# Splitting the expert weights W1 and W2 into fp16 halves: the work is shared out anew between the scalar, vector and gpsimd engines, and the semaphores around it change

A Trainium2 kernel in raw Bass, reviewed for correctness before it was run.

## The reference

~~~python
import numpy as np
import jax
import jax.numpy as jnp
def _softmax(x, axis=-1):
    return jax.nn.softmax(x, axis=axis)
def _gelu(x):
    return jax.nn.gelu(x, approximate=True)
def _silu(x):
    return jax.nn.silu(x)
def _sigmoid(x):
    return jax.nn.sigmoid(x)
def _layernorm(x, axis=-1, eps=1e-05):
    m = jnp.mean(x, axis=axis, keepdims=True)
    v = jnp.var(x, axis=axis, keepdims=True)
    return (x - m) / jnp.sqrt(v + eps)
def _scatter_add(tgt, idx, src, axis=0):
    return tgt.at[idx].add(src)
def _segment_sum(src, seg, n):
    return jax.ops.segment_sum(src, seg, n)
kernel_name = 'mk_gnn_ffn_d1_gnn_r32_9d902d'
def setup_inputs(seed: int=0):
    np.random.seed(seed)
    _w = jnp.asarray
    def _rec_inputs():
        import jax
        import jax.numpy as jnp
        _gk = jax.random.key(seed)
        x = -0.0006008 + 1.001 * jax.random.normal(jax.random.fold_in(_gk, 1), (3125, 256), jnp.float32)
        src = jax.random.randint(jax.random.fold_in(_gk, 2), (50000,), 0, 3125, jnp.int32)
        dst = jnp.minimum((3125 * jax.random.uniform(jax.random.fold_in(_gk, 3), (50000,)) ** 2.0).astype(jnp.int32), 99999)
        _o = jnp.argsort(dst, stable=True)
        src = src[_o]
        dst = dst[_o]
        edge_attr_16 = 0.000130101 + 1.00012 * jax.random.normal(jax.random.fold_in(_gk, 11), (50000, 16), jnp.float32)
        return (x, src, dst, edge_attr_16)
    x, src, dst, edge_attr_16 = _rec_inputs()
    def _L0_gnn_setup():
        import jax, jax.numpy as jnp
        import numpy as np
        N, NODE_DIM, EDGE_DIM, HIDDEN, E = (10000, 256, 16, 512, 10000)
        key = jax.random.key(seed)
        ks = jax.random.split(key, 12)
        def lin(kw, kb, fan_in, fan_out):
            bound = 1.0 / np.sqrt(fan_in)
            W = jax.random.uniform(kw, (fan_in, fan_out), jnp.float32, -bound, bound)
            b = jax.random.uniform(kb, (fan_out,), jnp.float32, -bound, bound)
            return (W, b)
        node_features = jax.random.normal(ks[0], (N, NODE_DIM), jnp.float32)
        edge_index = jax.random.randint(ks[1], (2, E), 0, N, jnp.int32)
        edge_features = jax.random.normal(ks[2], (E, EDGE_DIM), jnp.float32)
        mW1, mb1 = lin(ks[3], ks[4], 2 * NODE_DIM + EDGE_DIM, HIDDEN)
        mW2, mb2 = lin(ks[5], ks[6], HIDDEN, NODE_DIM)
        uW1, ub1 = lin(ks[7], ks[8], 2 * NODE_DIM, HIDDEN)
        uW2, ub2 = lin(ks[9], ks[10], HIDDEN, NODE_DIM)
        return {'node_features': node_features, 'edge_index': edge_index, 'edge_features': edge_features, 'mW1': mW1, 'mb1': mb1, 'mW2': mW2, 'mb2': mb2, 'uW1': uW1, 'ub1': ub1, 'uW2': uW2, 'ub2': ub2}
    _L0_gnn_all = _L0_gnn_setup()
    _L0_gnn_in = {k: v for k, v in _L0_gnn_all.items() if k in ('mW1', 'mb1', 'mW2', 'mb2', 'uW1', 'ub1', 'uW2', 'ub2')}
    del _L0_gnn_all
    def _L0_ffn_setup():
        import jax, jax.numpy as jnp
        import numpy as np
        E = 8
        K = 2
        D = 256
        H = 512
        DOUT = 256
        EPS = 1e-05
        key = jax.random.key(seed)
        ks = jax.random.split(key, 9)
        s = 0.02
        return {'x': jax.random.normal(ks[0], (4, 256, D), jnp.float32), 'gamma': 1.0 + 0.05 * jax.random.normal(ks[1], (D,), jnp.float32), 'beta': 0.05 * jax.random.normal(ks[2], (D,), jnp.float32), 'Wr': 0.01 * jax.random.normal(ks[3], (D, E), jnp.float32), 'br': jnp.zeros((E,), jnp.float32), 'W1': s * jax.random.normal(ks[4], (E, D, H), jnp.float32), 'b1': s * jax.random.normal(ks[5], (E, H), jnp.float32), 'W2': s * jax.random.normal(ks[6], (E, H, DOUT), jnp.float32), 'b2': s * jax.random.normal(ks[7], (E, DOUT), jnp.float32)}
    _L0_ffn_all = _L0_ffn_setup()
    _L0_ffn_in = {k: v for k, v in _L0_ffn_all.items() if k in ('gamma', 'beta', 'Wr', 'br', 'W1', 'b1', 'W2', 'b2')}
    del _L0_ffn_all
    return {'x': x, 'src': src, 'dst': dst, 'edge_attr_16': edge_attr_16, 'L0_gnn_mW1': _L0_gnn_in['mW1'], 'L0_gnn_mb1': _L0_gnn_in['mb1'], 'L0_gnn_mW2': _L0_gnn_in['mW2'], 'L0_gnn_mb2': _L0_gnn_in['mb2'], 'L0_gnn_uW1': _L0_gnn_in['uW1'], 'L0_gnn_ub1': _L0_gnn_in['ub1'], 'L0_gnn_uW2': _L0_gnn_in['uW2'], 'L0_gnn_ub2': _L0_gnn_in['ub2'], 'L0_ffn_gamma': _L0_ffn_in['gamma'], 'L0_ffn_beta': _L0_ffn_in['beta'], 'L0_ffn_Wr': _L0_ffn_in['Wr'], 'L0_ffn_br': _L0_ffn_in['br'], 'L0_ffn_W1': _L0_ffn_in['W1'], 'L0_ffn_b1': _L0_ffn_in['b1'], 'L0_ffn_W2': _L0_ffn_in['W2'], 'L0_ffn_b2': _L0_ffn_in['b2']}
def reference(x, src, dst, edge_attr_16, L0_gnn_mW1, L0_gnn_mb1, L0_gnn_mW2, L0_gnn_mb2, L0_gnn_uW1, L0_gnn_ub1, L0_gnn_uW2, L0_gnn_ub2, L0_ffn_gamma, L0_ffn_beta, L0_ffn_Wr, L0_ffn_br, L0_ffn_W1, L0_ffn_b1, L0_ffn_W2, L0_ffn_b2):
    import jax
    import jax.numpy as jnp
    def _L0_gnn_ref(node_features, edge_index, edge_features, mW1, mb1, mW2, mb2, uW1, ub1, uW2, ub2):
        import jax, jax.numpy as jnp
        import numpy as np
        N, NODE_DIM, EDGE_DIM, HIDDEN, E = (10000, 256, 16, 512, 10000)
        i_idx = edge_index[0]
        j_idx = edge_index[1]
        node_i = node_features[i_idx]
        node_j = node_features[j_idx]
        msg_input = jnp.concatenate([node_i, node_j, edge_features], axis=-1)
        h = jax.nn.relu(msg_input @ mW1 + mb1)
        messages = h @ mW2 + mb2
        aggregated = jax.ops.segment_sum(messages, i_idx, num_segments=node_features.shape[0])
        update_input = jnp.concatenate([node_features, aggregated], axis=-1)
        u = jax.nn.relu(update_input @ uW1 + ub1)
        updated = u @ uW2 + ub2
        return node_features + updated
    def _L0_ffn_ref(x, gamma, beta, Wr, br, W1, b1, W2, b2):
        import jax, jax.numpy as jnp
        import numpy as np
        E = 8
        K = 2
        D = 256
        H = 512
        DOUT = 256
        EPS = 1e-05
        mu = jnp.mean(x, axis=-1, keepdims=True)
        var = jnp.mean(jnp.square(x - mu), axis=-1, keepdims=True)
        xn = (x - mu) * jax.lax.rsqrt(var + EPS) * gamma + beta
        logits = jnp.einsum('bsd,de->bse', xn, Wr) + br
        top_vals, top_idx = jax.lax.top_k(logits, K)
        w = jax.nn.softmax(top_vals, axis=-1)
        w_full = jnp.einsum('bsk,bske->bse', w, jax.nn.one_hot(top_idx, E, dtype=w.dtype))
        y = jnp.zeros(x.shape[:-1] + (DOUT,), x.dtype)
        for e in range(E):
            h = jax.nn.gelu(jnp.einsum('bsd,dh->bsh', xn, W1[e]) + b1[e], approximate=False)
            y_e = jnp.einsum('bsh,hd->bsd', h, W2[e]) + b2[e]
            y = y + y_e * w_full[..., e, None]
        return y
    edge_index = jnp.stack([src, dst])
    x = x + _L0_gnn_ref(_layernorm(x, axis=-1), edge_index, edge_attr_16, L0_gnn_mW1, L0_gnn_mb1, L0_gnn_mW2, L0_gnn_mb2, L0_gnn_uW1, L0_gnn_ub1, L0_gnn_uW2, L0_gnn_ub2)
    x = x + _L0_ffn_ref(_layernorm(x, axis=-1)[None], L0_ffn_gamma, L0_ffn_beta, L0_ffn_Wr, L0_ffn_br, L0_ffn_W1, L0_ffn_b1, L0_ffn_W2, L0_ffn_b2)[0]
    return x
_drawn_inputs = setup_inputs
def setup_inputs(seed=0):
    import zlib
    import numpy as np
    out = dict(_drawn_inputs(seed))
    spreads = {'L0_ffn_br': (0.0, 0.304)}
    factors = {'edge_attr_16': 4.384,
     'L0_gnn_mb1': 5.464,
     'L0_gnn_ub1': 8.0,
     'L0_gnn_ub2': 4.354,
     'L0_ffn_gamma': 8.0,
     'L0_ffn_beta': 8.0,
     'L0_ffn_Wr': 2.925,
     'L0_ffn_b1': 21.917,
     'L0_ffn_b2': 8.0}
    for name, (base, spread) in spreads.items():
        noise = np.random.default_rng([zlib.crc32(name.encode()), seed]).standard_normal(out[name].shape)
        drawn = base * np.exp(spread * noise) if base else spread * noise
        out[name] = jnp.asarray(drawn.astype(out[name].dtype))
    for name, factor in factors.items():
        out[name] = (out[name] * factor).astype(out[name].dtype)
    return out
~~~

## The kernel before

This version passed the check below.

Parts that the change does not touch are left out, as marked.

~~~python
from contextlib import ExitStack
import concourse.bass as bass
from concourse import mybir
def build_kernel(nc, x, src, dst, edge_attr, mW1, mb1, mW2, mb2, uW1, ub1, uW2, ub2,
                 gamma, beta, Wr, br, W1, b1, W2, b2, out):
    F32, F16, BF16, I32 = mybir.dt.float32, mybir.dt.float16, mybir.dt.bfloat16, mybir.dt.int32
    ALU = mybir.AluOpType
    ACT = mybir.ActivationFunctionType
    AX = mybir.AxisListType
    ds = bass.ds
    N, D = x.shape
    E, EA = edge_attr.shape
    H = mW2.shape[0]
    NX, DM, HE = W1.shape
    EPS = 1e-5
    W = -(-N // 128)
    NP = W * 128
    TAIL = N - (W - 1) * 128
    EP = 125
    EC = E // EP
    PAIRS = (E + W * 255) // 256
    NT = 2 * PAIRS
    CH = EC // W
    RW = EA + 2
    LEAD = 4
    EVEN = 2 * LEAD
    KE = 6 * EA
    NA = 2 * NP
    NTE = (NA + NX * 127) // 128
    AHEAD = 4
    RING = 8
    ROUNDS = NTE // RING + 1
    KD, KH = D // 128, H // 128
    WC = KD * H
    NO_NODE = 200.0
    assert KH * DM == WC and HE == H and NTE == 57 and D == DM
    assert EP * EC == E and CH * W == EC and NT % 8 == 0 and W % 2 == 1
    recs_d = nc.dram_tensor("recs_d", [128 * NT, RW], F32, kind="Internal").ap()
    z_d = nc.dram_tensor("z_d", [NP, D], F32, kind="Internal").ap()
    y_d = nc.dram_tensor("y_d", [NA + 128 * NTE, D], F32, kind="Internal").ap()
    q_d = nc.dram_tensor("q_d", [NP, 2 * H], F16, kind="Internal").ap()
    with ExitStack() as ctx:
        def sb(name, shape, dt=F32):
            return ctx.enter_context(nc.sbuf_tensor("sb_" + name, list(shape), dt))
        def sem(name):
            return ctx.enter_context(nc.semaphore(name))
# ... lines 47 to 111 left out
        HT = [t4([KH, H]), t4([KH, H])]
# ... lines 113 to 132 left out
        W2p = r_w[:, 4096:4096 + NX * WC].bitcast(F16).rearrange("p (e s k d) -> p e s k d", e=NX, s=2, k=KH)
        wstage = r_xt[:, 0:6 * WC].rearrange("p (r w) -> p r w", r=6)
        t5 = carve(r_w, 0)
        rt = t5([4, W, NX])
# ... lines 137 to 197 left out
        f_sc, finv = sc[:, 1:2], sc[:, 2:3]
        g_z, g_1, g_h, g_2 = (sx[:, n:n + 1] for n in range(4))
        un1, g_o, un2 = (sx[:, n:n + 1] for n in range(4, 7))
        ps = [ctx.enter_context(nc.psum_tensor(f"ps{i}", [128, 512], F32)) for i in range(8)]
# ... lines 202 to 236 left out
        s_hz = sem("sums_zeroed")
        e_rec = [sem(f"records_in{i}") for i in range(2)]
        e_oh = sem("tile_onehot_made")
        e_sp = sem("group_split")
        e_tr = sem("group_transposed")
        e_te = sem("group_evacuated")
        e_q = [sem(f"q_rows_in{i}") for i in range(8)]
        e_s = sem("tile_summed")
        e_h1 = sem("hidden_first_half")
        e_h2 = sem("hidden_second_half")
        e_agg = sem("tile_aggregated")
        e_acc = sem("pair_accumulated")
        u_w = sem("update_weights_loaded")
        u_st = sem("u_sum_staged")
        u_tr = sem("u_sum_transposed")
        u_ht = sem("u_sum_evacuated")
        u_ag = sem("u_agg_made")
        u_ae = sem("u_agg_evacuated")
        u_u = sem("u_hidden_made")
        u_ue = sem("u_hidden_evacuated")
        u_o = sem("u_out_made")
        u_x = sem("u_x_updated")
        z_out = sem("z_stored")
        n_w = [sem(f"norm_chunk_in{i}") for i in range(2)]
        n_f = sem("norm_chunk_squared")
        n_r = sem("norm_sums_reduced")
        n_t = sem("norm_totals_made")
        n_q = sem("norm_totals_copied")
        n_s = sem("norms_made")
        n_gb = sem("gamma_beta_loaded")
        z_u = sem("z_variances_made")
        z_sd = sem("z_deviations_made")
        z_st = sem("z_tile_staged")
        z_1 = sem("z_first_half")
        z_2 = sem("z_second_half")
        z_tr = sem("z_tile_transposed")
        z_te = sem("z_tile_evacuated")
        z_lg = sem("z_logits_made")
        z_le = sem("z_logits_evacuated")
        z_gap = sem("z_gap_made")
        z_ex = sem("z_gap_exp")
        r_cnt = sem("route_counts_made")
        r_tot = sem("route_totals_made")
        r_slot = sem("route_slots_made")
        r_hot = sem("route_onehots_made")
        r_put = sem("route_placed")
        r_inv = sem("route_inverted")
        x_at = sem("x_indices_made")
        r_et = sem("expert_table_made")
        w_in = [sem(f"w_chunk_in{i}") for i in range(6)]
        w_a = sem("w_first_half")
        w_b = sem("w_second_half")
        b_in = sem("b2_loaded")
        b_p = sem("b2_parts_made")
        b_r = sem("b2_parts_placed")
        x_in = [sem(f"x_rows_in{i}") for i in range(RING)]
        x_tr = sem("x_rows_transposed")
        x_te = sem("x_rows_evacuated")
        x_h = sem("x_hidden_made")
        x_g = sem("x_hidden_gelu")
        x_h1 = sem("x_hidden_first_half")
        x_h2 = sem("x_hidden_second_half")
        x_o = sem("x_out_made")
        x_y = sem("x_out_weighted")
        x_sc = [sem(f"x_out_scattered{i}") for i in range(RING)]
        y_ld = [sem(f"y_loaded{i}") for i in range(5)]
        y_ad = sem("y_added")
        s_gp, s_gs, s_gd, s_ga = (sem(f"gates_{n}") for n in ("gpsimd", "sync", "vector", "scalar"))
        s_out = sem("result_stored")
        block = ctx.enter_context(nc.Block())
        def sel(ap, k, n=1):
            return ap[:, k:k + n] if isinstance(k, int) else ap[:, ds(k, n)]
        def gate(eng, passed):
            eng.sem_inc(passed, 1)
        def paired(eng, count, body):
            body(0, 0)
            body(1, 1)
            with eng.Fori(1, count // 2) as i:
                body(2 * i, 0)
                body(2 * i + 1, 1)
            body(count - 1, (count - 1) % 2)
        def static_ge(k, n):
            return (not isinstance(k, int)) or k >= n
        FULL = N - TAIL
        x_full = x[0:FULL, :].rearrange("(w p) d -> p w d", p=128)
        rec_rows = recs_d.rearrange("(q t) r -> q (t r)", q=128)
        row = lambda a: a.rearrange("(o n) -> o n", o=1)
        NCH = W // 4
        CHUNKS = [(c * 4, 4) for c in range(NCH)] + ([(NCH * 4, W - NCH * 4)] if W % 4 else [])
# ... lines 326 to 329 left out
        def pair_chunks(eng, update_chunk):
            with eng.Fori(0, (NCH - 2) // 2) as i:
                update_chunk(2 * i + 1, 1, 4, 4, 4)
                update_chunk(2 * i + 2, 0, 4, 4, 4)
        def w_half(n, s):
            half = W1p[:, n, s] if n < NX else W2p[:, n - NX, s]
            return half.rearrange("p k h -> p (k h)")
# ... lines 337 to 350 left out
        def _(sp):
# ... lines 352 to 416 left out
            for n in range(2 * NX):
                if n >= 6:
                    sp.wait_ge(w_b, n - 5)
                mat = W1 if n < NX else W2
                view = mat[n % NX].rearrange("(k p) h -> p k h", p=128)
                sp.dma_start(wstage[:, n % 6, :].rearrange("p (k h) -> p k h", h=mat.shape[2]), view).then_inc(w_in[n % 6], 16)
                if n == 3:
                    store_z(16, W)
# ... lines 425 to 440 left out
        def _(pool):
# ... lines 442 to 445 left out
            g.memset(rec[:, :, :, :].rearrange("p a b c -> p (a b c)"), 0.0).then_inc(s_padm, 1)
            pool.wait_ge(s_padm, 2)
            g.memset(rec[:, :, :, EA + 1:EA + 2].rearrange("p a b c -> p (a b c)"), NO_NODE).then_inc(s_padm, 1)
            pool.wait_ge(s_padm, 3)
            per, left = 2 * CH, NT
            n_pad = 0
            while left:
                m = min(per, left)
                pool.dma_start(rec_rows[:, (NT - left) * RW:(NT - left + m) * RW],
                               rec.rearrange("p a b c -> p (a b c)")[:, 0:m * RW]).then_inc(s_pad, 16)
                left -= m
# ... lines 457 to 463 left out
            g.iota(riota[:, :], [[-1, NX]], base=NX, channel_multiplier=0, allow_small_or_imprecise_dtypes=True).then_inc(s_cst, 1)
            g.iota(tile_no[:, :], [[1, ROUNDS * RING]], base=0, channel_multiplier=0, allow_small_or_imprecise_dtypes=True).then_inc(s_cst, 1)
            pool.wait_ge(s_cst, 10)
            g.affine_select(out=ident[:, :], in_=ident[:, :], compare_op=ALU.not_equal, fill=1.0,
                            base=0, pattern=[[-1, 128]], channel_multiplier=1).then_inc(s_cst, 1)
            g.affine_select(out=before[:, :], in_=before[:, :], compare_op=ALU.is_ge, fill=1.0,
                            base=0, pattern=[[-1, 128]], channel_multiplier=1).then_inc(s_cst, 1)
            pool.wait_ge(s_cst, 12)
            g.tensor_copy(identb[:, :], ident[:, :]).then_inc(s_cst, 1)
            g.tensor_copy(identh[:, :], ident[:, :]).then_inc(s_cst, 1)
            g.memset(ones3[:, :], 1.0).then_inc(s_cst, 1)
            for k in range(2):
                g.iota(place[:, k, :], [[256, W]], base=k + 1, channel_multiplier=2).then_inc(s_cst, 1)
            g.iota(padm[:, :], [[128, NTE]], base=NA + 1, channel_multiplier=1, allow_small_or_imprecise_dtypes=True).then_inc(s_cst, 1)
            pool.wait_ge(s_pad, 16 * n_pad)
            def scatter(k, par):
                pool.wait_ge(s_chunk, k + 1)
                gate(pool, s_gp)
                for c in range(CH):
                    g.indirect_dma_start(recs_d, bass.IndirectOffsetOnAxis(ap=idx_s[0:EP, par, c:c + 1], axis=0),
                                         rec[0:EP, par, c, :], None).then_inc(s_sc[par], 16)
            scatter(0, 0)
            pool.wait_ge(s_mx, 5)
            g.partition_all_reduce(mxa[:, :], mx[:, :], 128, bass.bass_isa.ReduceOp.max).then_inc(s_all, 1)
            scatter(1, 1)
            with pool.Fori(1, W // 2) as i:
                scatter(2 * i, 0)
                scatter(2 * i + 1, 1)
            scatter(W - 1, (W - 1) % 2)
            for par in range(2):
                pool.wait_ge(s_qst[par], 16 * ((W + 1 - par) // 2))
            def gather(i):
                for j in range(8):
                    if j % 4 == 0:
                        pool.wait_ge(e_rec[j // 4], 16 * (i + 1))
                    if static_ge(i, 1):
                        pool.wait_ge(e_s, 8 * i + j - 7)
                    gate(pool, s_gp)
                    g.indirect_dma_start(qg[:, j, :], None, q_d, bass.IndirectOffsetOnAxis(
                        ap=recg[:, j // 4, j % 4, EA:EA + 1].bitcast(I32), axis=0)).then_inc(e_q[j], 16)
            gather(0)
            with pool.Fori(1, NT // 8) as i:
                gather(i)
            pool.wait_ge(z_out, 48)
            def gather_rows(T, j):
                pool.wait_ge(x_at, T + 1)
                gate(pool, s_gp)
                g.indirect_dma_start(zt[:, j, :], None, z_d, bass.IndirectOffsetOnAxis(
                    ap=at_ring[:, j, 0:1], axis=0)).then_inc(x_in[j], 16)
            def experts_io(T, i, j):
                if not (isinstance(T, int) and T + AHEAD >= NTE):
                    gather_rows(T + AHEAD, (j + AHEAD) % RING)
                pool.wait_ge(x_y, T + 1)
                gate(pool, s_gp)
                g.indirect_dma_start(y_d, bass.IndirectOffsetOnAxis(ap=at_ring[:, j, 1:2], axis=0),
                                     yo[:, j, :], None).then_inc(x_sc[j], 16)
            for T in range(AHEAD):
                gather_rows(T, T)
            ring(pool, experts_io)
        @block.scalar
        def _(act):
            a = nc.scalar
            act.wait_ge(s_sqr, 1)
            act.wait_ge(s_cst, 10)
            a.activation(stat[:, 2, :], mv1[:, :, 1], ACT.Sqrt, bias=epsc[:, :], scale=1.0).then_inc(s_sd, 1)
            def node_tile(k, par):
                act.wait_ge(s_tp, k + 1)
                if static_ge(k, 1):
                    act.wait_ge(s_pq, 2 * k)
                a.activation(xTst.rearrange("p k n -> p (k n)"), ps[0][:, 0:D], ACT.Copy).then_inc(s_xT, 1)
                dst_t = xnT[:, :, k * 128:(k + 1) * 128] if isinstance(k, int) else xnT[:, :, ds(k * 128, 128)]
                a.activation(dst_t, ps[0][:, 0:D].rearrange("p (k n) -> p k n", k=KD), ACT.Copy).then_inc(s_xT, 1)
                act.wait_ge(s_pq, 2 * k + 1)
                pd = P12[:, k, 0, :] if isinstance(k, int) else P12[:, ds(k, 1), 0, :].rearrange("p a h -> p (a h)")
                a.activation(pd, ps[1][:, :], ACT.Copy).then_inc(s_pq1, 1)
                act.wait_ge(s_pq, 2 * k + 2)
                if static_ge(k, 2):
                    act.wait_ge(s_qst[par], 8 * k if par == 0 else 8 * k - 8)
                a.activation(qst[:, par, 0:H], ps[2][:, :], ACT.Copy).then_inc(s_pq1, 1)
            act.wait_ge(s_c6, 96)
            paired(act, W, node_tile)
            for n in range(2 * NX):
                act.wait_ge(n_w[n % 2], 16 * (n // 2 + 1))
                a.activation(wst[:, n % 2, :], wst[:, n % 2, :], ACT.Square, accum_out=fro[:, n:n + 1]).then_inc(n_f, 1)
            act.wait_ge(s_wp, 64)
            act.wait_ge(n_f, 2 * NX)
            a.activation(wst[:, 0, 0:NX * KH], b1c[:, :, :].rearrange("p a b -> p (a b)"), ACT.Square,
# ... lines 551 to 557 left out
            def evac(par):
                a.activation(trs[:, par, :], ps[7][:, :].bitcast(BF16), ACT.Copy).then_inc(e_te, 1)
            def edge_body(i, last=False):
                for j in range(8):
# ... lines 562 to 580 left out
            def update_chunk(c, par, n, nxt, prv):
                for m in range(KD):
                    act.wait_ge(u_ag, 2 * c + m + 1)
                    if static_ge(c, 1) and m == 0:
                        act.wait_ge(u_u, 4 * c)
                    a.activation(aggT[:, m, 0:n * 128], ps[1 + m][:, 0:n * 128], ACT.Copy).then_inc(u_ae, 1)
                if prv:
                    act.wait_ge(z_u, c)
                    a.activation(zr[:, 1, 0:prv], zr[:, 0, 0:prv], ACT.Sqrt).then_inc(z_sd, 1)
                for m in range(KH):
                    if m < nxt:
                        evacuate_sums(4 * c + 4 + m, m, 1 - par)
                    act.wait_ge(u_u, 4 * c + m + 1)
                    if m == 0 and static_ge(c, 1):
                        act.wait_ge(u_o, 4 * c)
                    a.activation(uT[:, m, 0:n * 128], ps[3 + m % 2][:, 0:n * 128], ACT.Relu,
                                 bias=ub1c[:, m:m + 1]).then_inc(u_ue, 1)
                for j in range(prv):
                    z_tile(4 * c - 4 + j, j)
            def evacuate_sums(t, j, par):
                act.wait_ge(u_tr, t + 1)
                gate(act, s_ga)
                cols = slice(j * 128, (j + 1) * 128)
                src_b = ps[0][:, :].rearrange("p (k n) -> p k n", k=KH)
                a.activation(HT[par][:, :, cols], src_b, ACT.Copy).then_inc(u_ht, 1)
            def z_tile(t, j):
                act.wait_ge(z_st, t + 1)
                zd = z16[:, t, 0:D] if isinstance(t, int) else z16[:, ds(t, 1), 0:D].rearrange("p a d -> p (a d)")
                a.activation(zd, zst[:, j % 2, :], ACT.Copy, scale=g_z).then_inc(z_1, 1)
                act.wait_ge(z_tr, t + 1)
                if static_ge(t, 1):
                    act.wait_ge(z_lg, t + 1)
                a.activation(zTst.rearrange("p k n -> p (k n)"), ps[7][:, 0:D], ACT.Copy).then_inc(z_te, 1)
                act.wait_ge(z_lg, t + 2)
                ld = lg[:, t, :] if isinstance(t, int) else lg[:, ds(t, 1), :].rearrange("p a d -> p (a d)")
                a.activation(ld, ps[7][:, D:D + NX], ACT.Copy).then_inc(z_le, 1)
            act.sem_inc(z_le, 1)
            for j in range(4):
                evacuate_sums(j, j, 0)
            update_chunk(0, 0, 4, 4, 0)
            pair_chunks(act, update_chunk)
            update_chunk(NCH - 1, (NCH - 1) % 2, 4, 1, 4)
            update_chunk(NCH, NCH % 2, 1, 0, 4)
            act.wait_ge(z_u, NCH + 1)
            a.activation(zr[:, 1, 0:1], zr[:, 0, 0:1], ACT.Sqrt).then_inc(z_sd, 1)
            z_tile(4 * NCH, 0)
            act.wait_ge(z_gap, 1)
            a.activation(rs[:, 3, :], rs[:, 2, :], ACT.Exp).then_inc(z_ex, 1)
            for n in range(2 * NX):
                act.wait_ge(w_in[n % 6], 16 * (n // 6 + 1))
                if n == NX:
                    act.wait_ge(r_slot, 1)
                a.activation(w_half(n, 0), wstage[:, n % 6, :], ACT.Copy, scale=g_1 if n < NX else g_2).then_inc(w_a, 1)
            round_now = [None]
            def gelu(T, i, j):
                if j == 0:
                    round_now[0] = round_experts(a, i)
                e = tile_expert(round_now[0], j)
                act.wait_ge(x_h, T + 1)
                if static_ge(T, 2):
                    act.wait_ge(x_h2, T - 1)
                for m in range(KH):
                    ins = a.activation(h32[:, j % 2, m * 128:(m + 1) * 128], ps[2 + j % 2][:, m * 128:(m + 1) * 128],
                                       ACT.Gelu, bias=b1c[:, ds(e, 1), m:m + 1].rearrange("p a b -> p (a b)"), scale=un1)
                ins.then_inc(x_g, 1)
            ring(act, gelu)
        @block.vector
        def _(dve):
            v = nc.vector
            made = [0]
            def own(instruction, also=None):
                instruction.then_inc(dv, 1)
                made[0] += 1
                dve.wait_ge(dv, made[0])
            def small(n):
                return sq_rows[:, n * W:(n + 1) * W]
            tmp_i = r_p[0:EP, 10000:10000 + EC].bitcast(I32)
            tmp_f = r_p[0:EP, 10400:10400 + EC]
            tmp2_i = r_p[0:EP, 10800:10800 + EC].bitcast(I32)
            tmp2_f = r_p[0:EP, 11200:11200 + EC]
            dve.wait_ge(s_src, 16)
            dve.wait_ge(s_cst, 2)
            own(v.tensor_scalar(tmp_i, src_i, 7, None, ALU.logical_shift_right))
            own(v.tensor_scalar(tmp2_i, src_i, 127, None, ALU.bitwise_and))
            own(v.tensor_copy(hi_b[0:EP, :], tmp_i))
            own(v.tensor_copy(lo_b[0:EP, :], tmp2_i))
            m3 = mask[0:EP]
            s3 = scan[0:EP]
            own(v.tensor_tensor(m3, hi_b[0:EP, :].unsqueeze(1).broadcast_to([EP, W, EC]),
                                iota_w[0:EP, :].unsqueeze(2).broadcast_to([EP, W, EC]), ALU.is_equal))
            mflat = m3.rearrange("p b c -> p (b c)")
            own(v.tensor_tensor_scan(s3.rearrange("p b c -> p (b c)"), mflat, mflat, 0.0, ALU.add, ALU.max))
            ends, cnt = small(0)[0:EP, :], small(1)[0:EP, :]
            own(v.tensor_copy(ends, s3[:, :, EC - 1]))
            own(v.tensor_copy(cnt[:, 0:1], ends[:, 0:1]))
            v.tensor_tensor(cnt[:, 1:W], ends[:, 1:W], ends[:, 0:W - 1], ALU.subtract).then_inc(s_cnt, 1)
            dve.wait_ge(s_cnt, 1)
            dve.wait_ge(s_tot, 1)
# ... lines 679 to 682 left out
            own(v.tensor_tensor_scan(small(3), small(2), small(2), 0.0, ALU.add, ALU.max))
            own(v.tensor_tensor(small(4), small(3), small(2), ALU.subtract))
            off = small(5)[0:EP, :]
            own(v.scalar_tensor_tensor(off, small(4)[0:EP, :], 256.0, pre, ALU.mult, ALU.add))
            own(v.tensor_tensor(off, off, ends, ALU.subtract))
            own(v.scalar_tensor_tensor(off, off, -1.0, cnt, ALU.add, ALU.add))
            OWN = 8
# ... lines 690 to 758 left out
            own(v.tensor_copy(cpart[0], cdup[:, :]))
            own(v.tensor_tensor(cdup[:, :], cdup[:, :], cpart[0], ALU.subtract))
            own(v.tensor_copy(cpart[1], cdup[:, :]))
            v.tensor_tensor(cpart[2], cdup[:, :], cpart[1], ALU.subtract).then_inc(s_sp, 1)
            chunk(2, 0, own)
            dve.wait_ge(s_x, 32)
# ... lines 765 to 785 left out
            def node(k, own_k):
# ... lines 787 to 790 left out
                mk, rk = (stat[:, n, k:k + 1] if isinstance(k, int) else stat[:, n, ds(k, 1)] for n in (0, 3))
                v.tensor_scalar(xstage, xk, mk, rk, ALU.subtract, ALU.mult).then_inc(s_xst, 1)
                dve.wait_ge(s_xst, k + 1)
                own_k(v.tensor_tensor(xk, xk, xstage, ALU.add))
                own_k(v.tensor_tensor(xk, xk, ub2b, ALU.add))
            def seconds(k, par):
                pd1 = P12[:, k, 0, :] if isinstance(k, int) else P12[:, ds(k, 1), 0, :].rearrange("p a h -> p (a h)")
                pd2 = P12[:, k, 1, :] if isinstance(k, int) else P12[:, ds(k, 1), 1, :].rearrange("p a h -> p (a h)")
                dve.wait_ge(s_pq1, 2 * k + 1)
                v.tensor_tensor(pd2, ps[1][:, :], pd1, ALU.subtract).then_inc(s_pq2, 1)
                dve.wait_ge(s_pq1, 2 * k + 2)
                v.tensor_tensor(qst[:, par, H:2 * H], ps[2][:, :], qst[:, par, 0:H], ALU.subtract).then_inc(s_pq2, 1)
            for c in range(LEAD, EVEN):
                node(2 * (c - LEAD), own)
# ... lines 805 to 839 left out
            def split(g, q):
# ... lines 841 to 850 left out
                if q == 1:
                    v.tensor_copy(block(1), block(0))
                    v.tensor_copy(block(2), block(0))
                    v.tensor_tensor(rest, raw, block(0), ALU.subtract).then_inc(e_sp, 1)
                if q == 2:
                    v.tensor_copy(block(3), rest).then_inc(e_sp, 1)
                if q == 3:
                    v.tensor_copy(block(4), block(3))
                    v.tensor_tensor(block(5), rest, block(3), ALU.subtract).then_inc(e_sp, 1)
            g_par = [0]
            def accumulate(p):
# ... lines 862 to 865 left out
            def edge_body(i, last=False):
                for j in range(8):
# ... lines 868 to 876 left out
                    v.scalar_tensor_tensor(h2[:, j % 4, :], ps[j % 4][:, :], 0.0, h1[:, j % 4, :],
                                           ALU.max, ALU.subtract).then_inc(e_h2, 1)
                    if j % 2 == 0 and (static_ge(i, 1) or j >= 4):
                        p = 4 * i + j // 2 - 2
# ... lines 881 to 908 left out
            dve.wait_ge(e_acc, PAIRS)
            def scale(out_f, bound, inverse=None):
                own(v.tensor_scalar(sxi[:, 0:1], bound.bitcast(I32), 23, None, ALU.logical_shift_right))
                own(v.tensor_scalar(sxi[:, 1:2], sxi[:, 0:1], 90.0, 190.0, ALU.max, ALU.min))
# ... lines 913 to 924 left out
            def update_results(c, n, prv, own_c):
# ... lines 926 to 933 left out
                def stage(j):
# ... lines 935 to 940 left out
                    zj = zst[:, j % 2, :]
                    own_c(v.scalar_tensor_tensor(zj, x_t(tz), mv[:, j, 0:1], gam, ALU.subtract, ALU.mult))
                    v.scalar_tensor_tensor(zj, zj, zr[:, 2, j:j + 1], bet, ALU.mult, ALU.add).then_inc(z_st, 1)
                for j in range(min(2, prv)):
                    stage(j)
                for j in range(max(n, prv)):
# ... lines 947 to 955 left out
                    if j < prv:
# ... lines 957 to 959 left out
                        a2 = z16[:, tz, D:2 * D] if isinstance(tz, int) else z16[:, ds(tz, 1), D:2 * D].rearrange("p a d -> p (a d)")
                        v.scalar_tensor_tensor(a2, zst[:, j % 2, :], g_z, a1, ALU.mult, ALU.subtract).then_inc(z_2, 1)
                    if j + 2 < prv:
                        stage(j + 2)
                if n:
                    v.tensor_scalar(zr[:, 0, 0:n], mv[:, 0:n, 1], 1.0 + EPS, EPS * EPS, ALU.mult, ALU.add).then_inc(z_u, 1)
            OWNC = 5 + 4 + 2 * 4
# ... lines 967 to 986 left out
            own(v.scalar_tensor_tensor(sx[:, 10:11], sx[:, 8:9], float(D) ** 0.5, sx[:, 9:10], ALU.mult, ALU.add))
            scale(g_z, sx[:, 10:11])
            scale(g_1, frs[:, 0:1])
            scale(g_2, frs[:, 1:2])
            own(v.tensor_tensor(sx[:, 11:12], sx[:, 8:9], sx[:, 9:10], ALU.add))
            own(v.scalar_tensor_tensor(sx[:, 11:12], sx[:, 11:12], float(D) ** 0.5, frs[:, 0:1], ALU.mult, ALU.mult))
            own(v.tensor_tensor(sx[:, 11:12], sx[:, 11:12], frs[:, 2:3], ALU.add))
            scale(g_h, sx[:, 11:12])
            own(v.tensor_tensor(sx[:, 12:13], g_z, g_1, ALU.mult))
            own(v.tensor_tensor(g_o, g_h, g_2, ALU.mult))
            own(v.reciprocal(un1, sx[:, 12:13]))
            own(v.reciprocal(un2, g_o))
            update_chunk(0, 0, 4, 4, 0)
            dve.sem_inc(z_2, 1)
            loop_base = made[0]
            pair_chunks(dve, update_chunk)
# ... lines 1003 to 1022 left out
            pick(rt[:, 3], rs[:, 1, :], rt[:, 1], rt[:, 2], rs[:, 7, :])
            v.tensor_tensor(rs[:, 2, :], rs[:, 1, :], rs[:, 0, :], ALU.subtract).then_inc(z_gap, 1)
            for k in range(2):
                own(v.tensor_copy(m2[:, :, k * W:(k + 1) * W], rt[:, k].rearrange("p w e -> p e w")))
# ... lines 1027 to 1029 left out
            own(v.tensor_copy(pr[:, 1, 0:1], pr[:, 0, 0:1]))
            v.tensor_tensor(pr[:, 1, 1:NX], pr[:, 0, 1:NX], pr[:, 0, 0:NX - 1], ALU.subtract).then_inc(r_cnt, 1)
            dve.wait_ge(z_ex, 1)
            own(v.tensor_scalar(rs[:, 4, :], rs[:, 3, :], 1.0, None, ALU.add))
# ... lines 1034 to 1039 left out
            own(v.tensor_tensor_scan(pr[:, 3, :], pr[:, 2, :], pr[:, 2, :], 0.0, ALU.add, ALU.max))
            own(v.tensor_tensor(pr[:, 4, :], pr[:, 3, :], pr[:, 2, :], ALU.subtract))
            own(v.scalar_tensor_tensor(pr[:, 5, :], pr[:, 4, :], 128.0, ps[6][:, 32:32 + NX], ALU.mult, ALU.add))
            own(v.tensor_tensor(pr[:, 5, :], pr[:, 5, :], pr[:, 0, :], ALU.subtract))
            own(v.scalar_tensor_tensor(pr[:, 5, :], pr[:, 5, :], -1.0, pr[:, 1, :], ALU.add, ALU.add))
            own(v.tensor_tensor(s2, s2, pr[:, 5, :].unsqueeze(2).broadcast_to([128, NX, 2 * W]), ALU.add))
            own(v.tensor_tensor(s2, s2, m2, ALU.mult))
            own(v.tensor_reduce(slot_f, s2.rearrange("p e a -> p a e"), AX.X, ALU.add))
            own(v.tensor_copy(slot_i[:, :], slot_f))
            v.tensor_copy(place_f, place[:, :, :].rearrange("p k w -> p (k w)"))
            own(v.tensor_scalar(low_i[:, :], slot_i[:, :], 127, None, ALU.bitwise_and))
            own(v.tensor_scalar(slot_i[:, :], slot_i[:, :], 7, None, ALU.logical_shift_right))
            v.tensor_copy(part_f[:, 0, :], low_i[:, :])
            own(v.tensor_copy(part_f[:, 1, :], slot_i[:, :]))
            for n in range(2 * W):
                if n >= 4:
                    dve.wait_ge(r_put, n - 3)
                v.tensor_scalar(row_hot[:, n % 4, :], iota[:, :], part_f[:, 0, n:n + 1], None, ALU.is_equal)
                v.tensor_scalar(tile_val[:, n % 4, 0:NTE], tile_no[:, 0:NTE], part_f[:, 1, n:n + 1], place_f[:, n:n + 1],
                                ALU.is_equal, ALU.mult)
                v.tensor_scalar(tile_val[:, n % 4, NTE:2 * NTE], tile_no[:, 0:NTE], part_f[:, 1, n:n + 1],
                                rs[:, 5 + n // W, n % W:n % W + 1], ALU.is_equal, ALU.mult).then_inc(r_hot, 1)
            dve.wait_ge(r_put, 2 * W)
            found = ps[7][:, 0:NTE]
            own(v.scalar_tensor_tensor(pad_of, found, 0.5, padm[:, :], ALU.is_lt, ALU.mult))
            v.scalar_tensor_tensor(at_tile[:, :, 1], found, -1.0, pad_of, ALU.add, ALU.add)
            own(v.tensor_scalar(bare, found, -1.0, 0.0, ALU.add, ALU.max))
            own(v.tensor_scalar(at_tile[:, :, 0], bare, 1, None, ALU.logical_shift_right))
            own(v.tensor_copy(weight[:, :], ps[7][:, NTE:2 * NTE]))
            def indices(T, i, j):
                if static_ge(i, 1):
                    dve.wait_ge(x_sc[j], 16 * i)
                v.tensor_copy(at_ring[:, j, :], at_tile[:, T, :]).then_inc(x_at, 1) if isinstance(T, int) else \
                    v.tensor_scalar(at_ring[:, j, :], at_tile[:, ds(T, 1), :].rearrange("p a b -> p (a b)"), 0, None,
                                    ALU.add).then_inc(x_at, 1)
            for T in range(AHEAD):
                indices(T, 0, T)
            own(v.memset(etab[:, :], 0.0))
            for e in range(NX - 1):
                own(v.scalar_tensor_tensor(etab[:, :], tile_no[:, :], pr[:, 3, e:e + 1], etab[:, :], ALU.is_ge, ALU.add))
            assert NX == RING == 8
            by_round = etab[:, :].rearrange("p (i j) -> p i j", j=RING)
            own(v.tensor_copy(ep[:, :], by_round[:, :, 0]))
            for j in range(1, RING):
                own(v.scalar_tensor_tensor(ep[:, :], by_round[:, :, j], float(NX ** j), ep[:, :], ALU.mult, ALU.add))
            v.tensor_copy(ep_i[:, :], ep[:, :]).then_inc(r_et, 1)
            dve.sem_inc(r_slot, 1)
            dve.wait_ge(r_et, 1)
            for n in range(2 * NX):
                dve.wait_ge(w_a, n + 1)
                v.scalar_tensor_tensor(w_half(n, 1), wstage[:, n % 6, :], g_1 if n < NX else g_2, w_half(n, 0),
                                       ALU.mult, ALU.subtract).then_inc(w_b, 1)
            dve.wait_ge(b_in, 16)
            own(v.tensor_scalar(b2s[0:NX, :], b2s[0:NX, :], g_o[0:NX, :], None, ALU.mult))
            own(v.tensor_copy(b2p[0][0:NX, :], b2s[0:NX, :]))
            own(v.tensor_tensor(b2s[0:NX, :], b2s[0:NX, :], b2p[0][0:NX, :], ALU.subtract))
            own(v.tensor_copy(b2p[1][0:NX, :], b2s[0:NX, :]))
            v.tensor_tensor(b2p[2][0:NX, :], b2s[0:NX, :], b2p[1][0:NX, :], ALU.subtract).then_inc(b_p, 1)
            def rows_T(T, j):
                dve.wait_ge(x_tr, T + 1)
                if static_ge(T, 2):
                    dve.wait_ge(x_h, T - 1)
                v.tensor_copy(zT[:, j % 2].rearrange("p a b -> p (a b)"),
                              ps[j % 2][:, 0:D].bitcast(F16)).then_inc(x_te, 1)
            def split_and_weigh(T, i, j):
                if not (isinstance(T, int) and T + AHEAD >= NTE):
                    indices(T + AHEAD, i + (j + AHEAD) // RING, (j + AHEAD) % RING)
                if not (isinstance(T, int) and T + 2 >= NTE):
                    rows_T(T + 2, j)
                dve.wait_ge(x_g, T + 1)
                if static_ge(T, 2):
                    dve.wait_ge(x_o, T - 1)
                one, two = (hp[:, j % 2, s * KH:(s + 1) * KH].rearrange("p a b -> p (a b)") for s in range(2))
                v.tensor_scalar(one, h32[:, j % 2, :], g_h, None, ALU.mult).then_inc(x_h1, 1)
                dve.wait_ge(x_h1, T + 1)
                v.scalar_tensor_tensor(two, h32[:, j % 2, :], g_h, one, ALU.mult, ALU.subtract).then_inc(x_h2, 1)
                if static_ge(T, 1):
                    weigh(T - 1, i if j else i - 1, (j - 1) % RING)
            def weigh(T, i, j):
                dve.wait_ge(x_o, T + 1)
                if static_ge(T, RING) and static_ge(i, 1):
                    dve.wait_ge(x_sc[j], 16 * i)
                v.tensor_scalar(yo[:, j, :], ps[4 + j % 2][:, 0:D], weight[:, T:T + 1] if isinstance(T, int) else weight[:, ds(T, 1)], un2,
                                ALU.mult, ALU.mult).then_inc(x_y, 1)
            rows_T(0, 0)
            rows_T(1, 1)
            ring(dve, split_and_weigh)
            weigh(NTE - 1, (NTE - 1) // RING, (NTE - 1) % RING)
            for n in range(5):
                dve.wait_ge(y_ld[n], 16)
                part = xs[:, 5 * n:5 * n + 5, :]
                own(v.tensor_tensor(part, part, y_in[:, 5 * n:5 * n + 5, 0, :], ALU.add))
                v.tensor_tensor(part, part, y_in[:, 5 * n:5 * n + 5, 1, :], ALU.add).then_inc(y_ad, 1)
        @block.tensor
        def _(pe):
# ... lines 1135 to 1251 left out
            def z_logits(t):
# ... lines 1253 to 1255 left out
                ins.then_inc(z_lg, 1)
            pe.sem_inc(z_lg, 1)
            def update_chunk(c, par, n, nxt, prv):
                cols = n * 128
# ... lines 1260 to 1309 left out
            pe.wait_ge(r_et, 1)
            pe.wait_ge(w_b, 2 * NX)
            pe.wait_ge(b_r, 48)
            def rows_T(T, i, j):
# ... lines 1314 to 1364 left out
_INS = ['x', 'src', 'dst', 'edge_attr_16', 'L0_gnn_mW1', 'L0_gnn_mb1', 'L0_gnn_mW2', 'L0_gnn_mb2', 'L0_gnn_uW1',
        'L0_gnn_ub1', 'L0_gnn_uW2', 'L0_gnn_ub2', 'L0_ffn_gamma', 'L0_ffn_beta', 'L0_ffn_Wr', 'L0_ffn_br',
        'L0_ffn_W1', 'L0_ffn_b1', 'L0_ffn_W2', 'L0_ffn_b2']
_OUTS = [((3125, 256), 'float32')]
def kernel(**inputs):
# ... lines 1370 to 1375 left out
    for name in _INS:
        a = _np.ascontiguousarray(inputs[name])
        arrays[f"in_{name}_dram"] = a
        args.append(nc.dram_tensor(f"in_{name}_dram", a.shape, _mybir.dt.from_np(a.dtype), kind="ExternalInput").ap())
    for i, (shape, dtype) in enumerate(_OUTS):
        dt = _mybir.dt.from_np(_np.dtype(dtype))
        args.append(nc.dram_tensor(f"out_{i}_dram", shape, dt, kind="ExternalOutput").ap())
# ... lines 1383 to 1387 left out
~~~

## The change

Each expert matrix is scaled by a power of two and split into an fp16 high part and an fp16 remainder. The remainder used to be made by the vector engine once it had finished routing. Now the scalar engine writes the fp16 high part and then scales the staged fp32 matrix in place, and the otherwise idle gpsimd engine subtracts the two. The split can then run beside the routing work, and the vector engine reaches the expert loop sooner.

~~~diff
--- before.py
+++ after.py
@@ -276,9 +276,8 @@
         z_gap = sem("z_gap_made")
         z_ex = sem("z_gap_exp")
         r_cnt = sem("route_counts_made")
         r_tot = sem("route_totals_made")
-        r_slot = sem("route_slots_made")
         r_hot = sem("route_onehots_made")
         r_put = sem("route_placed")
         r_inv = sem("route_inverted")
         x_at = sem("x_indices_made")
@@ -503,8 +502,11 @@
                         ap=recg[:, j // 4, j % 4, EA:EA + 1].bitcast(I32), axis=0)).then_inc(e_q[j], 16)
             gather(0)
             with pool.Fori(1, NT // 8) as i:
                 gather(i)
+            for n in range(2 * NX):
+                pool.wait_ge(w_a, n + 1)
+                g.tensor_tensor(w_half(n, 1), wstage[:, n % 6, :], w_half(n, 0), ALU.subtract).then_inc(w_b, 1)
             pool.wait_ge(z_out, 48)
             def gather_rows(T, j):
                 pool.wait_ge(x_at, T + 1)
                 gate(pool, s_gp)
@@ -627,11 +629,11 @@
             act.wait_ge(z_gap, 1)
             a.activation(rs[:, 3, :], rs[:, 2, :], ACT.Exp).then_inc(z_ex, 1)
             for n in range(2 * NX):
                 act.wait_ge(w_in[n % 6], 16 * (n // 6 + 1))
-                if n == NX:
-                    act.wait_ge(r_slot, 1)
-                a.activation(w_half(n, 0), wstage[:, n % 6, :], ACT.Copy, scale=g_1 if n < NX else g_2).then_inc(w_a, 1)
+                g_n = g_1 if n < NX else g_2
+                a.activation(w_half(n, 0), wstage[:, n % 6, :], ACT.Copy, scale=g_n)
+                a.activation(wstage[:, n % 6, :], wstage[:, n % 6, :], ACT.Copy, scale=g_n).then_inc(w_a, 1)
             round_now = [None]
             def gelu(T, i, j):
                 if j == 0:
                     round_now[0] = round_experts(a, i)
@@ -1082,14 +1084,9 @@
             own(v.tensor_copy(ep[:, :], by_round[:, :, 0]))
             for j in range(1, RING):
                 own(v.scalar_tensor_tensor(ep[:, :], by_round[:, :, j], float(NX ** j), ep[:, :], ALU.mult, ALU.add))
             v.tensor_copy(ep_i[:, :], ep[:, :]).then_inc(r_et, 1)
-            dve.sem_inc(r_slot, 1)
             dve.wait_ge(r_et, 1)
-            for n in range(2 * NX):
-                dve.wait_ge(w_a, n + 1)
-                v.scalar_tensor_tensor(w_half(n, 1), wstage[:, n % 6, :], g_1 if n < NX else g_2, w_half(n, 0),
-                                       ALU.mult, ALU.subtract).then_inc(w_b, 1)
             dve.wait_ge(b_in, 16)
             own(v.tensor_scalar(b2s[0:NX, :], b2s[0:NX, :], g_o[0:NX, :], None, ALU.mult))
             own(v.tensor_copy(b2p[0][0:NX, :], b2s[0:NX, :]))
             own(v.tensor_tensor(b2s[0:NX, :], b2s[0:NX, :], b2p[0][0:NX, :], ALU.subtract))
~~~

## The check

The check is the build for the chip, then a run in the instruction-level simulator with its race detector on. The run must end, and the outputs must be finite and agree with the reference within bounds. The ways it can end:

A. it passes
B. a data race: two accesses to the same memory (SBUF, PSUM or DRAM) that nothing orders, a PSUM bank conflict among them
C. a semaphore race: a wait that different increments can meet, or an increment or clear that is not ordered with a wait and can change what the wait sees
D. deadlock or hang: instructions wait on each other for ever, whether the build finds the cycle, the simulator stops, or the run times out
E. NaN or inf turns up in an output or on the way
F. wrong values: finite, but they differ from the reference by more than the check allows
G. a read of memory that was never written or still holds another tile's data, or an access out of bounds
H. the build refuses the kernel: no space, an operand or instruction that the hardware rules do not allow, or a check of the builder such as low-precision accumulation
I. the chip stops the program with an error

## The review, before the run

**Staging ring `wstage` (6 slots).** SP fills slot n%6 and ACT waits `w_in[n % 6]` at `16 * (n // 6 + 1)`. ACT reads the slot, then rewrites it, and `w_a` rises on the second activation. Pool waits `w_a >= n + 1`, reads the slot and raises `w_b`. SP refills for n >= 6 after `w_b >= n - 5`, which is Pool's finish of matrix n-6. The chain is closed, and ACT's in-place write is covered through `w_a`.

**One increment for two activations.** The first activation, which writes `w_half(n, 0)`, carries no increment. ACT completes in order, and `gelu` already relies on this by hanging `x_g` on the last of four activations. Safe.

**In-place scaling.** Activation 1 reads the slot and activation 2 overwrites it, with no wait between them. This is write-after-read on one strict-FIFO engine, not read-after-write: activation 2 reads the original staged data, not anything activation 1 wrote. An exact in-place activation has a precedent in `a.activation(wst[:, n % 2, :], wst[:, n % 2, :], ACT.Square, ...)`. The kernel does wait on itself for write-after-write (`act.wait_ge(n_f, 2 * NX)`), so a very strict detector remains a small doubt.

**Counts.** `w_a` and `w_b` each rise 16 times, each from one engine. PE waits `w_b >= 2 * NX` = 16, so both halves are complete before any expert matmul. No wait or increment of `r_slot` is left in the lines shown.

**Deadlock.** Pool enters its new loop after the last edge gather.
- ACT's side needs `z_gap` and `w_in`; neither needs later Pool work except `w_b`, which Pool supplies in order.
- SP issues n = 0..5 freely, with `store_z(16, W)` after n = 3, then follows `w_b`. Pool's later `z_out` wait needs only those stores.
- DVE no longer takes part. Its `indices` for T < 4 and its b2 work do not need Pool.
- No cycle found.

**Removed gate `r_slot`: the least trusted place.** `W2p` is `r_w[:, 4096:4096 + NX * WC]`, floats 4096 to 12287, while `t5 = carve(r_w, 0)` puts routing scratch in the same region from float 0.
- Before, W2p writes came after DVE routing twice over: through `r_slot`, and through `w_b >= 3` for n = 8. Now only `z_gap` precedes them, and DVE goes on using `rt`, `m2`, `s2`, `row_hot` and `tile_val` afterwards.
- If any t5 tile that is still in use reaches past float 4096, this is a race.
- By size, `rt` is 4*25*8 = 800. `m2` and `s2` are about 400 each, `row_hot` about 512, `tile_val` about 456, `rs` about 200, and the index tables a few hundred. The sum is roughly 3000 to 3500, under 4096. The carving lines are not all shown, so this is an estimate.
- Update-stage buffers in `r_w` should be finished by `z_gap`, because ACT's last `z_tile` waits `z_lg`.

**W1p.** High halves for n = 0..5 were already written during routing, so their area was already shared in time with it. The second halves and n = 6, 7 are now written early as well. The old code gated only n >= NX, which suggests W1p is clear of the routing scratch.

**DVE running ahead.** `b2s` is still guarded by `b_in`. `rows_T(0, 0)` still waits `x_tr`, which PE raises only after `w_b >= 16`, so expert buffers are not written early. SP's b2 load goes into a buffer whose placement is not shown.

**Operands.** Pool reads and writes SBUF only. All three patterns are [128, 1024]. Pool already writes an fp16 tile (`identh`). `ALU.subtract` with one fp32 and one fp16 input is an ordinary `tensor_tensor`. The GPSIMD Engine Reference page of the Trainium skill calls this slower than VectorE, which costs time but not correctness.

**Numerics.** The scales come from exponent arithmetic in `scale`, apparently powers of two, so the in-place scaling is exact. The remainder matches the old `wstage * g - half`. ACT computes in fp32.

A 0.57, B 0.29, C 0.01, D 0.03, E 0.01, F 0.03, G 0.01, H 0.04, I 0.01.

Forecast: A.

## The result

The version read memory that it had not written, or went out of bounds.

~~~text
RuntimeError: Attempt to read data for sbuf tensor sb_ep_i (id: 36) accessed memory that's uninitialized
~~~

## The repair

A later version passed the same check. Against the failing version:

~~~diff
--- before.py
+++ after.py
@@ -627,18 +627,19 @@
             a.activation(zr[:, 1, 0:1], zr[:, 0, 0:1], ACT.Sqrt).then_inc(z_sd, 1)
             z_tile(4 * NCH, 0)
             act.wait_ge(z_gap, 1)
             a.activation(rs[:, 3, :], rs[:, 2, :], ACT.Exp).then_inc(z_ex, 1)
             for n in range(2 * NX):
                 act.wait_ge(w_in[n % 6], 16 * (n // 6 + 1))
                 g_n = g_1 if n < NX else g_2
                 a.activation(w_half(n, 0), wstage[:, n % 6, :], ACT.Copy, scale=g_n)
                 a.activation(wstage[:, n % 6, :], wstage[:, n % 6, :], ACT.Copy, scale=g_n).then_inc(w_a, 1)
+            act.wait_ge(r_et, 1)
             round_now = [None]
             def gelu(T, i, j):
                 if j == 0:
                     round_now[0] = round_experts(a, i)
                 e = tile_expert(round_now[0], j)
                 act.wait_ge(x_h, T + 1)
                 if static_ge(T, 2):
                     act.wait_ge(x_h2, T - 1)
                 for m in range(KH):
~~~

## Why

**The fault.** The scalar engine reads the expert table `ep_i` with nothing that orders the read after the vector engine's write.

The table is written once, on the vector engine: `v.tensor_copy(ep_i[:, :], ep[:, :]).then_inc(r_et, 1)`. The scalar engine enters the expert loop with `ring(act, gelu)`. Its first step there is `if j == 0: round_now[0] = round_experts(a, i)`, followed by `e = tile_expert(round_now[0], j)`. The body of `round_experts` is left out, but its name, its use and the tool's `sb_ep_i` agree that it reads `ep_i`. The wait `act.wait_ge(x_h, T + 1)` comes after it. That wait does lead back to the table, since PE has `pe.wait_ge(r_et, 1)` before its expert work, but it arrives too late for the first read.

**How the old version was ordered.** It had two paths from the table to the scalar engine.
- At `n == NX` the scalar engine waited `r_slot`, which the vector engine raised just after issuing the copy into `ep_i`.
- The vector engine's `w_b` increments all came after its own `dve.wait_ge(r_et, 1)`. SP loads matrix 6 only after `w_b >= 1`, and the scalar engine waits for that load on `w_in[0] >= 32`. So scaling matrix 6 already implied a finished table.

The second path was the firm one. `dve.sem_inc(r_slot, 1)` stood before the vector engine's wait for its own copy, so `r_slot` alone was not tied to the copy's completion.

**What the change did.** It deleted `r_slot` and moved the `w_b` increments to Pool. Pool's loop waits only for `w_a`, so the circle scalar → Pool → SP → scalar now runs through all 16 matrices without the vector engine.

Meanwhile the vector engine, after `z_gap`, still has the counts, the slots, the 2 * W = 50 trips of the one-hot loop with its `r_put` waits, and the `etab` and `ep` arithmetic. By the code, the scalar engine got to `round_experts` first. The simulator found `ep_i` unwritten and stopped: "accessed memory that's uninitialized".

**The repair.** One line, `act.wait_ge(r_et, 1)`, is added after the scalar engine's split loop and before the ring. `r_et` is attached to the copy itself, so it rises when the table is written. It rises once, and all the waits on it shown ask for 1, so one more reader changes no count. This restores the missing order and does not merely silence the check. The split can still run beside the routing, because the wait stands after it.

The other parts of the change were left as they were and the later version passed: the in-place scaling, the subtraction on Pool, the `w_b` handover and the absence of `r_slot` as a guard over `W2p`. So none of them fails this check.

**What stays open.** The message names the tensor, not the reading instruction or its engine. That the reader is the scalar engine's first `round_experts` follows from the code and from the place of the repair. A later round is covered even without the repair, if rounds follow each other as `gelu` suggests: the scalar engine has then passed an `x_h` wait, hence PE's `r_et` wait.

## On a chip

On a chip it would be a real race: if the scalar engine got there first, it would take whatever bytes `ep_i` held, and `ds(e, 1)` could pick wrong bias columns for the first round of tiles. This rests on the code alone; no chip run is shown, and the outcome would depend on timing.

## The review in hindsight

The review missed it at the place it trusted least. Under "Removed gate `r_slot`" it noted that the old order held "twice over: through `r_slot`, and through `w_b >= 3` for n = 8", and that only `z_gap` was left. It then asked only which `W2p` writes the gate had held back, and worked out a memory overlap. It did not check whether anything later in the scalar engine's program leaned on the same order.

It followed the vector engine ahead ("DVE running ahead") but not the scalar engine, which had lost both ties to the vector engine's finished table. Reading on from the split loop would have shown `round_experts(a, i)` standing before `act.wait_ge(x_h, T + 1)`, and no `r_et` wait on the scalar engine in the lines shown, while PE has `pe.wait_ge(r_et, 1)`. The deleted `dve.sem_inc(r_slot, 1)` stood directly below the write of `ep_i`, which pointed at what the gate also published.

The count "No wait or increment of `r_slot` is left" was true and said nothing about this. The checks of the in-place scaling, the `w_a` and `w_b` counts, deadlock and the Pool operands were right, and the later passing run supports them.

## What to carry to other kernels

When a wait is deleted, or the increments behind a semaphore move to another engine, list everything the old wait implied and follow the waiting engine's program on to every later read or write that relied on it. Look also at reads that come before the first wait of the next loop, such as an index table fetched at the top of a round. Each engine that reads a table needs its own path from the instruction that writes it; a wait on another engine helps only once something carries that order over.
